# A change to a kernel

A Trainium2 kernel in raw Bass. Each change is traced through the code before it is run; then its result is given, and at the end why.

## The inputs

From the reference program:

~~~python
kernel_name = 'mk_gnn_ffn_d1_gnn_r8_74b079'
~~~

The reference program's inputs, by name, type and shape:

~~~text
x: float32 [1250, 512]
src: int32 [21250]
dst: int32 [21250]
edge_attr_64: float32 [21250, 64]
L0_gnn_W_e: float32 [64, 512]
L0_gnn_b_e: float32 [512]
L0_gnn_W1: float32 [512, 1024]
L0_gnn_b1: float32 [1024]
L0_gnn_g1: float32 [1024]
L0_gnn_beta1: float32 [1024]
L0_gnn_W2: float32 [1024, 512]
L0_gnn_b2: float32 [512]
L0_gnn_g2: float32 [512]
L0_gnn_beta2: float32 [512]
L0_gnn_eps: float32 []
L0_ffn_gate_weight: float32 [512, 16]
L0_ffn_w1: float32 [16, 512, 512]
L0_ffn_b1: float32 [16, 512]
L0_ffn_w2: float32 [16, 512, 512]
L0_ffn_b2: float32 [16, 512]
~~~

## The kernel

This version passes the check below. Parts that the changes do not touch are left out, as marked.

~~~python
from contextlib import ExitStack
import concourse.bass as bass
from concourse import mybir
ALU = mybir.AluOpType
ACT = mybir.ActivationFunctionType
AX = mybir.AxisListType
F32 = mybir.dt.float32
F16 = mybir.dt.float16
I32 = mybir.dt.int32
U32 = mybir.dt.uint32
INPUTS = ["x", "src", "dst", "edge_attr_64", "L0_gnn_W_e", "L0_gnn_b_e", "L0_gnn_W1", "L0_gnn_b1", "L0_gnn_g1",
          "L0_gnn_beta1", "L0_gnn_W2", "L0_gnn_b2", "L0_gnn_g2", "L0_gnn_beta2", "L0_gnn_eps",
          "L0_ffn_gate_weight", "L0_ffn_w1", "L0_ffn_b1", "L0_ffn_w2", "L0_ffn_b2"]
def gnn_ffn_kernel(nc, x, src, dst, edge_attr, W_e, b_e, W1, b1, g1, beta1, W2, b2, g2, beta2, eps,
                   gate_w, fw1, fb1, fw2, fb2, out):
    N, H = x.shape
    E, ED = edge_attr.shape
    P = 125
    NT = N // P
    HK = H // 128
    J = 5
    SB = E // (P * J)
    XG = 2
    WIN = 64
    NWIN = -(-N // WIN)
    NPAD = N + WIN
    H2 = W1.shape[1]
    F1 = H2 // 128
    EX = gate_w.shape[1]
    K = N // EX * 2
    KH = K // 2
    LN_EPS = BN_EPS = 1e-5
    W_SCALE = 64.0
    CH = [(0, 375), (375, 375), (750, 500)]
    ZC = 250
    ZPARTS = 3
    ZSTEPS = 8
    ZHEAD = SB - ZPARTS * ZSTEPS
    YC = [(0, 250), (250, 375), (625, 625)]
    SOON = 5
    BITS = 30
    DIGIT = 3
    ROUNDS = 5
    LANES = 1 << DIGIT
    FAR = 1000.0
    A_SCALE = 1024.0
    E_SCALE = 8.0
    RING = 4
    CREDIT = RING * J
    XR = 4
    YR = 3
    RH = 6
# ... lines 53 to 59 left out
    SPRAY = ((0, 112), (112, P))
# ... lines 61 to 66 left out
    with ExitStack() as ctx:
        def sb(name, shape, dt):
            return ctx.enter_context(nc.sbuf_tensor(name, shape, dt))
        def sem(name):
            return ctx.enter_context(nc.semaphore(name))
        bank = [ctx.enter_context(nc.psum_tensor(f"bank{i}", [128, 512], F32)) for i in range(8)]
        node_rows = nc.dram_tensor("node_rows", (N, H), F32).ap()
        token_rows = nc.dram_tensor("token_rows", (N, H), F32).ap()
        def part(j):
            return j // 2
        def edges_landed(w, i):
            slot = i % SB % RING
            uses = SB // RING + (slot < SB % RING)
            return slot, w * (32 * uses) + (32 * uses + 32 if i >= SB else i // RING * 32 + 32)
        def rows_landed(w, i, j):
            n = 1 + (part(j) < 2)
            uses = SB // RING + (i % RING < SB % RING)
            return w * (16 * n * uses) + (i // RING + 1) * (16 * n)
        xs_home = sb("xs_home", [128, NT * H], F32)
        xs = xs_home[0:P, :].rearrange("p (t h) -> p t h", t=NT)
        rows_z2 = sb("rows_z2", [128, NT * H], F32)
        aggT = sb("aggT", [128, HK, NPAD], F32)
        big = sb("big", [128, 2 * 2 * J * H], F32)
# ... lines 90 to 95 left out
        def edge_take(parts, words):
            nonlocal edge_words
            edge_words += words
            return edge_home[0:parts, edge_words - words:edge_words]
# ... lines 100 to 120 left out
        n_out = sb("n_out", [P, 1], F32)
        early = sb("early", [SB, 1], F32)
        n_pass_f = sb("n_pass_f", [1, 1], F32)
        n_pass_i = sb("n_pass_i", [1, 1], I32)
        diff = sb("diff", [128, 128], F32)
        ident = sb("ident", [128, 128], F32)
        ident16 = sb("ident16", [128, 128], F16)
        before16 = sb("before16", [128, 128], F16)
        ones = sb("ones", [128, 128], F32)
        ones16 = sb("ones16", [128, 128], F16)
        zeros = sb("zeros", [128, 256], F32)
        iota_win = sb("iota_win", [P, WIN], F32)
        iota_slot = sb("iota_slot", [P, K], F16)
        eps1 = sb("eps1", [128, 1], F32)
        idle = sb("idle", [128, 12], F32)
        stats = sb("stats", [P, NT, 6], F32)
        mean_var = sb("mean_var", [P, NT, 2], F32)
        rstd = sb("rstd", [P, NT], F32)
        shift_mean = sb("shift_mean", [P, NT], F32)
        std = sb("std", [P, NT], F32)
        vecA = sb("vecA", [3 * F1 + 3 * HK, 128], F32)
        vecB = sb("vecB", [2 * EX * HK, 128], F32)
        colA = sb("colA", [128, 3 * F1 + 3 * HK], F32)
        colB = sb("colB", [128, 2 * EX * HK], F32)
        st1 = sb("st1", [128, F1, 1 + ZPARTS, 6], F32)
        mv1 = sb("mv1", [128, F1, 2], F32)
        st2 = sb("st2", [128, HK, 3, 6], F32)
        mv2 = sb("mv2", [128, HK, 2], F32)
        bn_sd = sb("bn_sd", [128, 2, F1], F32)
        bn_rs = sb("bn_rs", [128, 2, F1], F32)
        bn_sc = sb("bn_sc", [128, 2, F1], F32)
        bn_ms = sb("bn_ms", [128, 2, F1], F32)
        bn_bi = sb("bn_bi", [128, 2, F1], F32)
        gate_s = sb("gate_s", [128, HK, EX], F32)
        gate16 = sb("gate16", [128, HK, 2, EX], F16)
        logits = sb("logits", [P, NT, EX], F32)
        lmax = sb("lmax", [P, NT], F32)
# ... lines 158 to 191 left out
        def row(r, j):
            return rows[:, r * J + j, :] if r < 2 else late_rows[r - 2][:, j, :]
# ... lines 194 to 196 left out
        def take(parts, words):
            nonlocal o
            o += words
            return big[0:parts, o - words:o]
# ... lines 201 to 220 left out
        def z1_of(f, n0, nn):
            return z1_parts[f][:, n0:n0 + nn] if n0 < ZPARTS * ZC else z1T[:, f, n0:n0 + nn]
        def h1_16(f, n0, nn):
            return z1T[:, f, n0:n0 + nn].bitcast(F16).rearrange("p (w n) -> p w n", w=2)
# ... lines 225 to 231 left out
        be_high = pair16[0][bias_rows, 1, 1, 0:H]
        be_scaled = pair16[0][bias_rows, 1, 1, H:3 * H].bitcast(F32)
        ends = [pair16[i][0:SB, 0, 0, :].bitcast(I32)[:, 0:P * J] for i in range(2)]
        ends_f = [pair16[i][0:SB, 0, 1, :].bitcast(F32)[:, 0:P * J] for i in range(2)]
        wide = aggT[:].rearrange("p k n -> p (k n)")
        e_raw = [raw[0][:], raw[1][:], edge_home[:, 0:2 * HK * H].rearrange("p (m w) -> p m w", m=2)]
        e_raw += [pair16[0][:].rearrange("p w a h -> p (w a h)").bitcast(F32).rearrange("p (m w) -> p m w", m=2)]
        e_raw += [home[:, 0:2 * HK * H].rearrange("p (m w) -> p m w", m=2) for home in (xs_home, wide)]
        e32 = [home.rearrange("p m (k f) -> p m k f", k=HK) for home in e_raw]
        down16 = [pair16[1][:, b, :, :] for b in range(2)]
        xn2 = aggT[0:P, :, :].rearrange("p k n -> p (k n)")[:, 0:NT * H].rearrange("p (t h) -> p t h", t=NT)
        x16T = big[:, NT * H:NT * H + NT * HK * P].bitcast(F16).rearrange("p (t w k n) -> p t w k n", t=NT, w=2, n=P)
        affT = z2T[:, 0, :]
        at_least = z2T[:, 1, :]
        logitsT = rows_z2[0:2 * EX, 2 * N + NT * 128:3 * N + NT * 128]
        assert 3 * N + NT * 128 <= NT * H
        aff_lanes = rows_z2[0:P, 2 * N:2 * N + NT * 128].rearrange("p (t e l) -> p t e l", t=NT, e=EX)
        picked = bank[1][0:KH, 320:326]
        b1c, g1c, be1c = (colA[:, i * F1:(i + 1) * F1] for i in range(3))
        b2c, g2c, be2c = (colA[:, 3 * F1 + i * HK:3 * F1 + (i + 1) * HK] for i in range(3))
        x_in = [sem(f"x_in{g}") for g in range(NT // XG)]; dst_in = sem("dst_in"); src_in = sem("src_in"); params_in = sem("params_in"); vec_in = sem("vec_in")
        w1_in = sem("w1_in"); w2_in = sem("w2_in");
        iotas = sem("iotas"); consts = sem("consts")
        mv_ready = sem("mv_ready"); hot_clear = sem("hot_clear"); std_ready = sem("std_ready"); xn_ready = sem("xn_ready")
        be_hi = sem("be_hi"); norm_ready = sem("norm_ready"); tab_out = sem("tab_out")
        xt_ps = sem("xt_ps"); xt_sb = [sem(f"xt_sb{i}") for i in range(2)]; eps_ready = sem("eps_ready");
        ends_f_ready = sem("ends_f_ready"); ends_ps = sem("ends_ps"); src_i_ready = sem("src_i_ready"); base_ready = sem("base_ready"); pass_step = sem("pass_step"); base_ps = sem("base_ps")
        out_count = sem("out_count"); out_ps = sem("out_ps"); pass_ready = sem("pass_ready")
        vec_ps = sem("vec_ps"); We_ready = sem("We_ready"); zero_ps = sem("zero_ps")
        dve_step = sem("dve_step"); We_hi_ready = sem("We_hi_ready")
        edge_in = [sem(f"edge_in{r}") for r in range(RING)]
        row_in = [[sem(f"row_in{r}{c}") for c in "abc"] for r in range(RING)]
        edge_hi = sem("edge_hi"); edge_lo = sem("edge_lo"); edge_tr = sem("edge_tr"); edge_cp = sem("edge_cp")
        edge_ps = sem("edge_ps"); row_used = sem("row_used"); msg_ready = sem("msg_ready"); folded = sem("folded")
        rel_ready = sem("rel_ready"); acc_done = sem("acc_done"); sum_out = sem("sum_out"); sum_turned = sem("sum_turned")
        pool_turn = sem("pool_turn"); agg_ready = sem("agg_ready")
        z1_ps = sem("z1_ps"); z1_sb = sem("z1_sb"); part_hi = sem("part_hi"); part_lo = sem("part_lo"); part_ps = sem("part_ps"); part_sb = sem("part_sb"); bn1_mv = sem("bn1_mv"); bn1_sd = sem("bn1_sd")
        bn1_ready = sem("bn1_ready"); h1_ready = sem("h1_ready")
        z2_ps = sem("z2_ps"); z2_sb = sem("z2_sb"); bn2_mv = sem("bn2_mv"); bn2_sd = sem("bn2_sd")
        bn2_ready = sem("bn2_ready"); y_ready = sem("y_ready"); y_ps = sem("y_ps"); x2_ready = sem("x2_ready")
        xn2_ready = sem("xn2_ready")
        rows_out = sem("rows_out"); x2_out = sem("x2_out"); xt2_ps = sem("xt2_ps"); xt2_hi = sem("xt2_hi"); xt2_sb = sem("xt2_sb"); logitT_ps = sem("logitT_ps"); logitT_sb = sem("logitT_sb")
        logit_ps = sem("logit_ps"); lsub_ready = sem("lsub_ready"); exp_ready = sem("exp_ready")
        search = sem("search"); aff_ready = sem("aff_ready"); affT_ps = sem("affT_ps"); affT_ready = sem("affT_ready")
        kept = sem("kept"); kth_ps = sem("kth_ps"); count_ps = sem("count_ps")
        above_ready = sem("above_ready"); above_ps = sem("above_ps"); taken_ready = sem("taken_ready")
        taken_ps = sem("taken_ps");
        pick_ready = sem("pick_ready"); pick_ps = sem("pick_ps"); idx_ready = sem("idx_ready")
        xg_in = [sem(f"xg_in{b}") for b in range(XR)]
        ew_in = [[sem(f"ew_in{b}{m}") for m in range(2)] for b in range(RH)]
        W1_hi = sem("W1_hi"); W1_lo = sem("W1_lo"); W2_hi = sem("W2_hi"); W2_lo = sem("W2_lo")
        gate_hi = sem("gate_hi"); gate_lo = sem("gate_lo"); h_hi = sem("h_hi"); h_lo = sem("h_lo")
        h1_hi = sem("h1_hi"); h1_lo = sem("h1_lo")
        gelu_ready = sem("gelu_ready"); h_high = sem("h_high"); h_low = sem("h_low"); down_hi = sem("down_hi"); down_lo = sem("down_lo")
        gat_step = sem("gat_step"); gat_ready = sem("gat_ready")
        xT_ps = sem("xT_ps"); xT_sb = sem("xT_sb"); h_ps = sem("h_ps")
        yT_ps = sem("yT_ps"); yT_sb = sem("yT_sb"); yt_ps = sem("yt_ps"); yw_ready = [sem(f"yw_ready{a}") for a in range(2)]; scattered = sem("scattered")
        y_out = [sem(f"y_out{b}") for b in range(2)]
        block = ctx.enter_context(nc.Block())
        @block.sync
        def _(sp):
            for g in range(NT // XG):
                for r0, r1 in SPRAY:
                    sp.dma_start(xs[r0:r1, g * XG:(g + 1) * XG, :],
                                 x_t[r0:r1, g * XG:(g + 1) * XG, :]).then_inc(x_in[g], 16)
            def load_edges(i):
                for r0, r1 in SPRAY:
                    sp.dma_start(edge[i % RING][r0:r1].rearrange("p j c -> p (j c)"), ea_t[i, r0:r1, :]
                                 ).then_inc(edge_in[i % RING], 16)
# ... lines 301 to 305 left out
            for g in range(NT // XG):
                sp.wait_ge(xn_ready, (g + 1) * XG)
                for r0, r1 in SPRAY:
                    sp.dma_start(by_tile(node_rows)[r0:r1, g * XG:(g + 1) * XG, :],
                                 xn[r0:r1, g * XG:(g + 1) * XG, :]).then_inc(tab_out, 16)
            load_edges(1)
            o = 0
# ... lines 313 to 328 left out
            def load_expert(e, m):
                w = (fw1_t, fw2_t)[m]
                sp.dma_start(e_raw[e % RH][:, m, :].rearrange("p (k f) -> p k f", k=HK), w[e]
                             ).then_inc(ew_in[e % RH][m], 16)
            def reload(e):
                sp.wait_ge(h_ps, (e - RH) * HK + HK)
                load_expert(e, 0)
                sp.wait_ge(down_lo, (e - RH + 1) * HK)
                load_expert(e, 1)
# ... lines 338 to 350 left out
            for g in range(NT // XG):
                for r0, r1 in SPRAY:
                    sp.dma_start(xs[r0:r1, g * XG:(g + 1) * XG, :],
                                 x_t[r0:r1, g * XG:(g + 1) * XG, :]).then_inc(x_in[g], 16)
            for m in range(2):
                load_expert(1, m)
            for g in range(NT // XG):
                sp.wait_ge(x2_ready, (g + 1) * XG)
                for r0, r1 in SPRAY:
                    sp.dma_start(out_t[r0:r1, g * XG:(g + 1) * XG, :],
                                 xs[r0:r1, g * XG:(g + 1) * XG, :]).then_inc(x2_out, 16)
            for t in range(0, NT, XG):
                sp.wait_ge(xn2_ready, t + XG)
                for r0, r1 in SPRAY:
                    sp.dma_start(by_tile(token_rows)[r0:r1, t:t + XG, :], xn2[r0:r1, t:t + XG, :]).then_inc(rows_out, 16)
            sp.wait_ge(x2_out, 16 * NT)
            for m in range(2):
# ... lines 368 to 407 left out
            def gather(e):
                pool.wait_ge(idx_ready, e + 1)
                if e >= XR:
                    pool.wait_ge(xT_ps, (e - XR) * 2 + 2)
                pool.sem_inc(pool_turn, 1)
                for a in range(2):
                    pool.indirect_dma_start(xg[e % XR][:, a, :], None, token_rows,
                                            bass.IndirectOffsetOnAxis(idx[:, e, a:a + 1], 0)
                                            ).then_inc(xg_in[e % XR], 16)
            def scatter(e):
                pool.wait_ge(yw_ready[0], e + 1)
                pool.wait_ge(yw_ready[1], e + 1)
                pool.sem_inc(pool_turn, 1)
                for a in range(2):
                    pool.indirect_dma_start(out, bass.IndirectOffsetOnAxis(idx[:, e, a:a + 1], 0),
                                            yw[e % YR][:, a, :], None, compute_op=ALU.add
                                            ).then_inc(y_out[e % 2], 16)
            def scatter_end(e):
                pool.wait_ge(y_out[e % 2], e // 2 * 32 + 32)
                pool.sem_inc(scattered, 1)
# ... lines 428 to 442 left out
        def _(act):
# ... lines 444 to 446 left out
            def load_table(func):
                act.activation(idle[:, loads[0]:loads[0] + 1], ones[:, 0:1], func)
                loads[0] += 1
# ... lines 450 to 452 left out
            def deviations(g):
                act.wait_ge(mv_ready, g + 1)
                act.activation(std[:, g * XG:(g + 1) * XG], mean_var[:, g * XG:(g + 1) * XG, 1], ACT.Sqrt,
                               bias=LN_EPS).then_inc(std_ready, 1)
            def normalise(g):
                act.wait_ge(norm_ready, g + 1)
                for t in range(g * XG, (g + 1) * XG):
                    act.activation(xn[:, t, :], xs[:, t, :], ACT.Identity, scale=rstd[:, t:t + 1],
                                   bias=shift_mean[:, t:t + 1]).then_inc(xn_ready, 1)
# ... lines 462 to 477 left out
            def edge_columns(b):
                turned = bank[5][:].bitcast(F16)[:, 0:J * 128].rearrange("p (j c) -> p j c", j=J)
                act.activation(edge_T[b][:, :, 0:P], turned[:, :, 0:P], ACT.Copy)
                act.activation(edge_hi_T[b][0:ED, :, 0:P], turned[0:ED, :, 0:P], ACT.Copy).then_inc(edge_cp, 1)
# ... lines 482 to 485 left out
            act.wait_ge(vec_in, 16 * 9)
            act.activation(gate16[:, :, 0, :], gate_s[:], ACT.Copy, scale=W_SCALE).then_inc(gate_hi, 1)
            act.wait_ge(pass_ready, 1)
            n_pass = act.value_load(n_pass_i[0:1, 0:1], min_val=1, max_val=2 + NWIN)
            def sum_copy(n, b):
                act.wait_ge(folded, n * J + 2 * J)
                act.wait_ge(sum_turned, n + 1)
                act.activation(fold_sum[:], bank[6 + b][:, 0:H // 2], ACT.Copy, scale=1.0 / E_SCALE).then_inc(sum_out, 1)
            def W1_high(k):
                act.activation(W1_16[:, 0, k, :], W1_32[:, k, :], ACT.Copy, scale=W_SCALE).then_inc(W1_hi, 1)
            def part_high(w, c):
                act.wait_ge(acc_done, w * SB + (c * ZSTEPS + ZHEAD))
                act.activation(part16[:, 0, :, :], aggT[:, :, c * ZC:(c + 1) * ZC], ACT.Copy).then_inc(part_hi, 1)
            def part_copy(w, q, b):
                c, f = divmod(q, F1)
                act.wait_ge(part_ps, w * (ZPARTS * F1) + (q + 1))
                act.activation(z1_parts[f][:, c * ZC:(c + 1) * ZC], bank[6 + b][:, H // 2:H // 2 + ZC], ACT.Identity,
                               scale=1.0 / W_SCALE, bias=b1c[:, f:f + 1]).then_inc(part_sb, 1)
            def step(w, i):
                n, b = w * SB + i, i % 2
# ... lines 506 to 529 left out
            def add_bias_1(f):
                n0, nn = CH[2]
                act.wait_ge(z1_ps, f + 1)
                act.activation(z1T[:, f, n0:n0 + nn], bank[f][:, 0:nn], ACT.Identity,
                               scale=1.0 / W_SCALE, bias=b1c[:, f:f + 1]).then_inc(z1_sb, 1)
            def W2_high(f):
                act.activation(W2_16[:, 0, f, :], W2_raw[:, f * H:(f + 1) * H], ACT.Copy,
                               scale=W_SCALE).then_inc(W2_hi, 1)
            def bn1_deviations(i):
                f0, f1 = (0, SOON) if i == 0 else (SOON, F1)
                act.wait_ge(bn1_mv, i + 1)
                act.activation(bn_sd[:, 0, f0:f1], mv1[:, f0:f1, 1], ACT.Sqrt, bias=BN_EPS).then_inc(bn1_sd, 1)
            def silu_1(q):
                (n0, nn), f = CH[q // F1], q % F1
                act.wait_ge(bn1_ready, 1 if f < SOON else 2)
                if q >= 4:
                    act.wait_ge(h1_lo, q - 3)
                act.activation(silu[q % 4][:, 0:nn], z1_of(f, n0, nn), ACT.Silu,
                               scale=bn_sc[:, 0, f:f + 1], bias=bn_bi[:, 0, f:f + 1]).then_inc(h1_ready, 1)
            n0, nn = CH[2]
            act.wait_ge(agg_ready, 1)
# ... lines 551 to 564 left out
            silu_1(2)
            silu_1(3)
            add_bias_1(SOON + 2)
            load_table(ACT.Sqrt)
            bn1_deviations(1)
            load_table(ACT.Silu)
            for q in range(4, 3 * F1):
                silu_1(q)
            load_table(ACT.Sqrt)
            act.wait_ge(bn2_mv, 1)
            act.activation(bn_sd[:, 1, 0:HK], mv2[:, :, 1], ACT.Sqrt, bias=BN_EPS).then_inc(bn2_sd, 1)
            load_table(ACT.Silu)
            act.wait_ge(bn2_ready, 1)
            for n0, nn in YC:
                for f in range(HK):
                    act.activation(z2T[:, f, n0:n0 + nn], z2T[:, f, n0:n0 + nn], ACT.Silu,
                                   scale=bn_sc[:, 1, f:f + 1], bias=bn_bi[:, 1, f:f + 1]).then_inc(y_ready, 1)
            load_table(ACT.Sqrt)
            def deviations_2(g):
                act.wait_ge(mv_ready, NT // XG + g + 1)
                act.activation(std[:, g * NT // 2:(g + 1) * NT // 2],
                               mean_var[:, g * NT // 2:(g + 1) * NT // 2, 1], ACT.Sqrt,
                               bias=LN_EPS).then_inc(std_ready, 1)
            def logits_copy(c):
                cols = slice(c * 4 * P, min((c + 1) * 4, NT) * P)
                act.wait_ge(logitT_ps, c + 1)
                act.activation(logitsT[:, cols], bank[3 + c][0:2 * EX, 0:cols.stop - cols.start],
                               ACT.Copy).then_inc(logitT_sb, 1)
            deviations_2(0)
            for t in range(NT):
                act.wait_ge(xt2_ps, t + 1)
                act.activation(x16T[:, t, 0, :, :], bank[t % 3][:, 0:HK * P].rearrange("p (k n) -> p k n", k=HK),
                               ACT.Copy).then_inc(xt2_hi, 1)
                if t == 3:
                    deviations_2(1)
            for c in range(3):
                logits_copy(c)
            load_table(ACT.Exp)
            act.wait_ge(lsub_ready, 1)
            act.activation(lexp[:], lsub[:], ACT.Exp, scale=1.0 / W_SCALE).then_inc(exp_ready, 1)
            load_table(ACT.Gelu_apprx_tanh)
            act.wait_ge(affT_ps, 1)
            for c, n in ((1, 4), (2, 2)):
                act.activation(affT[:, c * 4 * P:(c * 4 + n) * P], bank[c][:, 0:n * P],
                               ACT.Copy).then_inc(affT_ready, 1)
            def columns(e):
                act.wait_ge(xT_ps, e * 2 + 2)
                act.activation(xT[e % 2][:, :, 0:KH], bank[0][:, 0:HK * KH].rearrange("p (k c) -> p k c", k=HK),
                               ACT.Copy).then_inc(xT_sb, 1)
            def gelu(e, half):
                act.wait_ge(h_ps, e * HK + half * 2 + 2)
                for f in (half * 2, half * 2 + 1):
                    act.activation(h32[e % 2][:, f, :], bank[2 + half][:, f % 2 * K:(f % 2 + 1) * K],
                                   ACT.Gelu_apprx_tanh,
                                   bias=colB[:, e * HK + f:e * HK + f + 1]).then_inc(gelu_ready, 1)
                act.wait_ge(gelu_ready, e * HK + half * 2 + 2)
                act.activation(hT[e % 2][:, 0, half * 2:half * 2 + 2, :], h32[e % 2][:, half * 2:half * 2 + 2, :],
                               ACT.Copy).then_inc(h_high, 1)
            def down_high(e):
                act.wait_ge(ew_in[e % RH][1], e // RH * 16 + 16)
                if e >= 2:
                    act.wait_ge(yT_ps, (e - 1) * HK)
                for c in range(HK):
                    cols = slice(c * H, (c + 1) * H)
                    act.activation(down16[e % 2][:, 0, cols], e_raw[e % RH][:, 1, cols], ACT.Copy,
                                   scale=W_SCALE).then_inc(down_hi, 1)
            def weigh(e):
                if e >= YR:
                    act.wait_ge(scattered, e - YR + 1)
                act.wait_ge(gat_ready, e + 1)
                act.wait_ge(yt_ps, e * 2 + 2)
                act.activation(yw[e % YR][:, 1, :], bank[7][0:KH, :], ACT.Copy,
                               scale=gat[:, e, 1:2]).then_inc(yw_ready[1], 1)
            def expert(e):
                gelu(e, 0)
# ... lines 640 to 645 left out
                for d in range(HK):
                    act.wait_ge(yT_ps, e * HK + d // 2 * 2 + 2)
                    act.activation(yT[e % 2][:, d, :], bank[4 + d // 2][:, d % 2 * K:(d % 2 + 1) * K], ACT.Identity,
                                   scale=1.0 / W_SCALE,
                                   bias=colB[:, e * HK + EX * HK + d:e * HK + EX * HK + d + 1]).then_inc(yT_sb, 1)
            down_high(0)
            columns(0)
# ... lines 653 to 656 left out
        def _(dve):
            steps = [0]
            def then(ins):
                steps[0] += 1
                ins.then_inc(dve_step, 1)
                dve.wait_ge(dve_step, steps[0])
            def layernorm_stats(source, ready, g, between=None):
                tiles = range(g * NT // 2, (g + 1) * NT // 2)
                for t in tiles:
                    if between:
                        between(t)
                    last = dve.bn_stats(stats[:, t, :], source[:, t, :])
                then(last)
                for t in tiles:
                    last = dve.bn_aggr(mean_var[:, t, :], stats[:, t, :])
                last.then_inc(ready, 1)
            def layernorm_rows(source, to, ready, g):
                t0, t1 = g * NT // 2, (g + 1) * NT // 2
                dve.wait_ge(std_ready, NT // XG + g + 1)
                then(dve.reciprocal(rstd[:, t0:t1], std[:, t0:t1]))
                for t in range(t0, t1):
                    dve.tensor_scalar(to[:, t, :], source[:, t, :], mean_var[:, t, 0:1], rstd[:, t:t + 1],
                                      ALU.subtract, ALU.mult).then_inc(ready, 1)
            dve.memset(ones[:], 1.0).then_inc(consts, 1)
            dve.memset(ones16[:], 1.0).then_inc(consts, 1)
            dve.memset(zeros[:], 0.0).then_inc(consts, 1)
            dve.wait_ge(iotas, 1)
            dve.tensor_scalar(ident[:], diff[:], 0.0, None, ALU.is_equal).then_inc(consts, 1)
            dve.tensor_scalar(ident16[:], diff[:], 0.0, None, ALU.is_equal).then_inc(consts, 1)
            def by_lane(bk):
                return bk[0:P, 0:J * SB].rearrange("p (j s) -> p s j", j=J)
            def statistics(g):
                tiles = range(g * XG, (g + 1) * XG)
                dve.wait_ge(x_in[g], 32)
                for t in tiles:
                    last = dve.bn_stats(stats[:, t, :], xs[:, t, :])
                then(last)
                for t in tiles:
                    last = dve.bn_aggr(mean_var[:, t, :], stats[:, t, :])
                last.then_inc(mv_ready, 1)
            def norm_terms(g):
                cols = slice(g * XG, (g + 1) * XG)
                dve.wait_ge(std_ready, g + 1)
                then(dve.reciprocal(rstd[:, cols], std[:, cols]))
                dve.scalar_tensor_tensor(out=shift_mean[:, cols], in0=mean_var[:, cols, 0], scalar=-1.0,
                                         in1=rstd[:, cols], op0=ALU.mult, op1=ALU.mult).then_inc(norm_ready, 1)
            dve.wait_ge(src_in, 32)
            dve.tensor_copy(ends_f[1], ends[1]).then_inc(ends_f_ready, 1)
# ... lines 705 to 766 left out
            def node_columns(t):
                dve.wait_ge(xt_ps, t + 1)
                dve.tensor_scalar(aggT[:, :, t * P:(t + 1) * P],
                                  bank[t % 2][:, 0:HK * P].rearrange("p (k n) -> p k n", k=HK),
                                  eps1[:, 0:1], None, ALU.mult).then_inc(xt_sb[1], 1)
            def edge_low(i):
                dve.wait_ge(edge_hi, i + 1)
                dve.tensor_tensor(edge_hl[i][:, :, 1, :], edge[i], edge_hl[i][:, :, 0, :],
                                  ALU.subtract).then_inc(edge_lo, 1)
# ... lines 776 to 802 left out
            def accumulate(k, b):
                base = dve.value_load(base_i[0:1, bass.ds(k + 1, 1)], min_val=0, max_val=N - 1)
                window = aggT[:, :, bass.ds(base, WIN)]
                window = window.rearrange("p (a k) n -> p a k n", a=2)
                return dve.tensor_tensor(window, bank[6 + b][:, 0:HK * WIN]
                                         .rearrange("p (k a n) -> p a k n", k=HK // 2, a=2), window, ALU.add)
            def W1_low(w, k):
                dve.wait_ge(W1_hi, w * HK + (k + 1))
                dve.scalar_tensor_tensor(out=W1_16[:, 1, k, :], in0=W1_32[:, k, :], scalar=W_SCALE,
                                         in1=W1_16[:, 0, k, :], op0=ALU.mult, op1=ALU.subtract).then_inc(W1_lo, 1)
            def part_low(w, c):
                dve.wait_ge(part_hi, w * ZPARTS + (c + 1))
                dve.tensor_tensor(part16[:, 1, :, :], aggT[:, :, c * ZC:(c + 1) * ZC], part16[:, 0, :, :],
                                  ALU.subtract).then_inc(part_lo, 1)
            def part_statistics(w, q):
                c, f = divmod(q, F1)
                dve.wait_ge(part_sb, w * (ZPARTS * F1) + (q + 3))
                dve.bn_stats(st1[:, f, c, :], z1_parts[f][:, c * ZC:(c + 1) * ZC])
            def step(w, i):
# ... lines 822 to 830 left out
                for j in range(J):
                    dve.wait_ge(edge_ps, n * J + j + 1)
                    dve.wait_ge(row_in[i % RING][part(j)], rows_landed(w, i, j))
                    dve.scalar_tensor_tensor(out=bank[j][0:P, :], in0=row(i % RING, j), scalar=E_SCALE,
                                             in1=bank[j][0:P, :], op0=ALU.mult, op1=ALU.add).then_inc(row_used, 1)
                dve.wait_ge(sum_turned, n + 2)
                dve.wait_ge(acc_done, n + 1)
# ... lines 838 to 855 left out
            def W2_low(f):
                dve.wait_ge(W2_hi, f + 1)
                dve.scalar_tensor_tensor(out=W2_16[:, 1, f, :], in0=W2_raw[:, f * H:(f + 1) * H],
                                         scalar=W_SCALE, in1=W2_16[:, 0, f, :], op0=ALU.mult,
                                         op1=ALU.subtract).then_inc(W2_lo, 1)
            def z1_statistics(f):
                n0, nn = CH[2]
                dve.wait_ge(z1_sb, f + 1)
                then(dve.bn_stats(st1[:, f, ZPARTS, :], z1T[:, f, n0:n0 + nn]))
                last = dve.bn_aggr(mv1[:, f, :], st1[:, f, :, :].rearrange("p c s -> p (c s)"))
                if f in (SOON - 1, F1 - 1):
                    last.then_inc(bn1_mv, 1)
            def coefficients(i, k0, k, mv, g, beta, sd_sem, landed, ready):
                dve.wait_ge(sd_sem, landed)
                then(dve.reciprocal(bn_rs[:, i, k0:k], bn_sd[:, i, k0:k]))
                then(dve.tensor_tensor(bn_sc[:, i, k0:k], bn_rs[:, i, k0:k], g[:, k0:k], ALU.mult))
                then(dve.tensor_tensor(bn_ms[:, i, k0:k], bn_sc[:, i, k0:k], mv[:, k0:k, 0], ALU.mult))
                dve.tensor_tensor(bn_bi[:, i, k0:k], beta[:, k0:k], bn_ms[:, i, k0:k], ALU.subtract).then_inc(ready, 1)
            def split_h1(c, f0=0, f1=F1):
                n0, nn = CH[c]
                for f in range(f0, f1):
                    q = c * F1 + f
                    v = h1_16(f, n0, nn)
                    dve.wait_ge(h1_ready, q + 1)
                    dve.tensor_copy(v[:, 0, :], silu[q % 4][:, 0:nn]).then_inc(h1_hi, 1)
                    dve.wait_ge(h1_hi, q + 1)
                    dve.tensor_tensor(v[:, 1, :], silu[q % 4][:, 0:nn], v[:, 0, :], ALU.subtract).then_inc(h1_lo, 1)
            def bias_2(c):
                n0, nn = CH[c]
                for d in range(HK):
                    q = c * HK + d
                    dve.wait_ge(z2_ps, q + 1)
                    dve.tensor_scalar(z2T[:, d, n0:n0 + nn], bank[q % 8][:, 0:nn], 1.0 / W_SCALE, b2c[:, d:d + 1],
                                      ALU.mult, ALU.add).then_inc(z2_sb, 1)
                    dve.wait_ge(z2_sb, q + 1)
                    last = dve.bn_stats(st2[:, d, c, :], z2T[:, d, n0:n0 + nn])
# ... lines 892 to 901 left out
            coefficients(0, 0, SOON, mv1, g1c, be1c, bn1_sd, 1, bn1_ready)
            W2_low(2 + SOON)
            z1_statistics(SOON)
            split_h1(0, 0, 2)
            z1_statistics(SOON + 1)
            split_h1(0, 2, 4)
            z1_statistics(SOON + 2)
            coefficients(0, SOON, F1, mv1, g1c, be1c, bn1_sd, 2, bn1_ready)
            split_h1(0, 4, F1)
            split_h1(1)
            bias_2(0)
            split_h1(2)
            bias_2(1)
            bias_2(2).then_inc(bn2_mv, 1)
            coefficients(1, 0, HK, mv2, g2c, be2c, bn2_sd, 1, bn2_ready)
            def add_x(t):
                dve.wait_ge(x_in[t // XG], 64)
                dve.wait_ge(y_ps, t + 1)
                dve.tensor_tensor(xs[:, t, :], xs[:, t, :], bank[t % 8][0:P, :], ALU.add).then_inc(x2_ready, 1)
            def add_ahead(t):
                add_x(t + 1)
                dve.wait_ge(x2_ready, t + 1)
            add_x(0)
            layernorm_stats(xs, mv_ready, 0, between=add_ahead)
            for t in range(NT // 2 + 1, NT):
                add_x(t)
            layernorm_rows(xs, xn2, xn2_ready, 0)
            def x16T_low(t):
                dve.wait_ge(xt2_hi, t + 1)
                dve.tensor_tensor(x16T[:, t, 1, :, :], bank[t % 3][:, 0:HK * P].rearrange("p (k n) -> p k n", k=HK),
                                  x16T[:, t, 0, :, :], ALU.subtract).then_inc(xt2_sb, 1)
            def first_lows(t):
                for i in {7: (0, 1), 9: (2,)}.get(t, ()):
                    x16T_low(i)
            dve.wait_ge(x2_ready, NT)
            layernorm_stats(xs, mv_ready, 1, between=first_lows)
            x16T_low(3)
            layernorm_rows(xs, xn2, xn2_ready, 1)
            for t in range(4, NT):
                x16T_low(t)
            dve.wait_ge(logit_ps, 1)
            parts = bank[7][0:P, 0:NT * 2 * EX].rearrange("p (t w e) -> p t w e", t=NT, w=2)
            then(dve.tensor_copy(logits[:], parts[:, :, 1, :]))
            then(dve.tensor_tensor(logits[:], parts[:, :, 0, :], logits[:], ALU.add))
            then(dve.tensor_reduce(lmax[:], logits[:], AX.X, ALU.max))
            dve.tensor_tensor(lsub[:], logits[:], lmax[:].unsqueeze(2).to_broadcast([P, NT, EX]),
                              ALU.subtract).then_inc(lsub_ready, 1)
            dve.wait_ge(exp_ready, 1)
            then(dve.tensor_reduce(lsum[:], lexp[:], AX.X, ALU.add))
            then(dve.reciprocal(linv[:], lsum[:]))
            then(dve.tensor_tensor(aff[:], lexp[:], linv[:].unsqueeze(2).to_broadcast([P, NT, EX]), ALU.mult))
            dve.tensor_copy(aff_lanes, aff[:].unsqueeze(3).to_broadcast([P, NT, EX, LANES])).then_inc(aff_ready, 1)
            dve.memset(place[:], BITS - DIGIT)
            then(dve.memset(kth_bits[:], 0))
            dve.tensor_copy(tok_aff[:, :, :, 0], tok[:].unsqueeze(2).to_broadcast([P, NT, EX]))
            then(dve.tensor_scalar(tok_aff[:, :, :, 1], aff[:], A_SCALE, None, ALU.mult))
# ... lines 958 to 962 left out
            with dve.Fori(0, BITS // DIGIT // ROUNDS) as turn:
              for u in range(ROUNDS):
# ... lines 965 to 969 left out
                dve.wait_ge(search, i * 6 + 2)
                dve.tensor_scalar(keep[:], reached[:], float(K), None, ALU.is_ge).then_inc(kept, 1)
                dve.tensor_scalar(lane_bits[:], lane_bits[:], DIGIT, None,
                                  ALU.logical_shift_right).then_inc(search, 1)
                dve.wait_ge(count_ps, i + 1)
                dve.tensor_scalar(digit[:], bank[3][:, 0:1], -1.0, None, ALU.add).then_inc(search, 1)
                dve.wait_ge(search, i * 6 + 4)
                dve.scalar_tensor_tensor(out=kth_bits[:], in0=digit[:], scalar=place[:, 0:1], in1=kth_bits[:],
                                         op0=ALU.logical_shift_left, op1=ALU.bitwise_or).then_inc(search, 1)
                dve.tensor_scalar(place[:], place[:], -float(DIGIT), None, ALU.add).then_inc(search, 1)
                dve.wait_ge(search, i * 6 + 6)
            dve.wait_ge(kth_ps, 1)
            then(dve.tensor_copy(kth[:], bank[3][0:P, 128:256].rearrange("p (e l) -> p e l", l=LANES)[:, :, 0]))
            def per_token(v):
                return v.unsqueeze(1).to_broadcast([P, NT, EX])
# ... lines 985 to 992 left out
            then(dve.tensor_tensor(taken_eq[:], fits[:], equal[:], ALU.mult))
            dve.tensor_tensor(taken[:], above[:], taken_eq[:], ALU.add).then_inc(taken_ready, 1)
            dve.wait_ge(taken_ps, 1)
            then(dve.scalar_tensor_tensor(out=slot[:].rearrange("p e t -> p t e"), in0=taken[:], scalar=-FAR,
                                          in1=before[1], op0=ALU.mult, op1=ALU.add))
            def choose(e):
                if e >= 2:
                    dve.wait_ge(pick_ps, e - 1)
                for t in range(NT):
                    last = dve.tensor_scalar(pick[e % 2][:, t, :], iota_slot[:], slot[:, e, t:t + 1],
                                             None, ALU.is_equal)
                last.then_inc(pick_ready, 1)
            def indices(e):
                dve.wait_ge(pick_ps, e + 1)
                v = picked.rearrange("p (a c) -> p a c", a=2)
                dve.tensor_scalar(gat_high[e % 2][:], v[:, :, 1], 1.0 / A_SCALE, None, ALU.mult).then_inc(gat_step, 1)
                dve.wait_ge(gat_step, e + 1)
                dve.scalar_tensor_tensor(out=gat[:, e, :], in0=v[:, :, 2], scalar=1.0 / A_SCALE, in1=gat_high[e % 2][:],
                                         op0=ALU.mult, op1=ALU.add).then_inc(gat_ready, 1)
                dve.tensor_copy(idx[:, e, :], v[:, :, 0]).then_inc(idx_ready, 1)
            def columns(e):
                dve.wait_ge(xT_ps, e * 2 + 1)
                dve.tensor_copy(xT[e % 2][:, :, KH:K], bank[1][:, 0:HK * KH].rearrange("p (k c) -> p k c", k=HK)
                                ).then_inc(xT_sb, 1)
            def weigh(e):
                if e >= YR:
                    dve.wait_ge(scattered, e - YR + 1)
                dve.wait_ge(gat_ready, e + 1)
                dve.wait_ge(yt_ps, e * 2 + 1)
                dve.tensor_scalar(yw[e % YR][:, 0, :], bank[6][0:KH, :], gat[:, e, 0:1], None,
                                  ALU.mult).then_inc(yw_ready[0], 1)
            def low_h(e, half):
                b, f = e % 2, slice(half * 2, half * 2 + 2)
                dve.wait_ge(h_high, e * 2 + half + 1)
                dve.tensor_tensor(hT[b][:, 1, f, :], h32[b][:, f, :], hT[b][:, 0, f, :],
                                  ALU.subtract).then_inc(h_low, 1)
            def down_low(e):
                for c in range(HK):
                    cols = slice(c * H, (c + 1) * H)
                    dve.wait_ge(down_hi, e * HK + c + 1)
                    dve.scalar_tensor_tensor(out=down16[e % 2][:, 1, cols], in0=e_raw[e % RH][:, 1, cols],
                                             scalar=W_SCALE, in1=down16[e % 2][:, 0, cols],
                                             op0=ALU.mult, op1=ALU.subtract).then_inc(down_lo, 1)
            def expert(e):
                if e + 3 < EX:
# ... lines 1038 to 1071 left out
            def node_transposes(t):
                pe.wait_ge(xn_ready, t + 1)
                if t >= 2:
                    pe.wait_ge(xt_sb[t % 2], t // 2)
                for k in range(HK):
                    last = pe.transpose(bank[t % 2][:, k * P:(k + 1) * P], xn[:, t, k * 128:(k + 1) * 128],
                                        ident[0:P, 0:P])
                last.then_inc(xt_ps, 1)
# ... lines 1080 to 1085 left out
            def edge_transposes(m, b):
                pe.wait_ge(edge_lo, m + 2)
                for j in range(J):
                    last = pe.transpose(bank[5][:].bitcast(F16)[:, j * 128:j * 128 + P],
                                        edge_hl[b][:, j, :, :].rearrange("p a c -> p (a c)"),
                                        ident16[0:P, 0:P])
                last.then_inc(edge_tr, 1)
# ... lines 1093 to 1105 left out
            def fold(j, b):
                for a in range(2):
                    last = pe.matmul(bank[6 + b][a * WIN:(a + 1) * WIN, 0:H // 2], onehot[b][:, j, :],
                                     msg[:, b * J + j, a * (H // 2):(a + 1) * (H // 2)],
                                     start=(j == 0), stop=(j == J - 1), skip_group_check=True)
                last.then_inc(folded, 1)
            def turn_sum(n, b):
                pe.wait_ge(sum_out, n + 1)
                for k in range(HK // 2):
                    last = pe.transpose(bank[6 + b][:, k * 128:(k + 1) * 128], fold_sum[:, k * 128:(k + 1) * 128],
                                        ident[:])
                last.then_inc(sum_turned, 1)
            def edge_product(j, b):
                pe.matmul(bank[j][0:P, :], edge_T[b][:, j, 0:P], We_hi[:], start=True, stop=False,
                          skip_group_check=True)
                pe.matmul(bank[j][0:P, :], edge_hi_T[b][:, j, 0:P], We_lo[0:ED + 2, :], start=False, stop=True,
                          skip_group_check=True).then_inc(edge_ps, 1)
            def product(bk, n, weights, values, begin=True, end=True):
                for p, (i, j) in enumerate(((0, 0), (0, 1), (1, 0))):
                    for k in range(n):
                        last = pe.matmul(bk, weights(i, k), values(j, k), start=(begin and p == k == 0),
                                         stop=(end and p == 2 and k == n - 1), skip_group_check=True)
                return last
            def part_product(w, q, b):
                c, f = divmod(q, F1)
                if f == 0:
                    pe.wait_ge(W1_lo, w * HK + HK)
                    pe.wait_ge(part_lo, w * ZPARTS + (c + 1))
                pe.wait_ge(part_sb, w * (ZPARTS * F1) + (q + 1))
                product(bank[6 + b][:, H // 2:H // 2 + ZC], HK, lambda i, k: W1_16[:, i, k, f * 128:(f + 1) * 128],
                        lambda j, k: part16[:, j, k, :]).then_inc(part_ps, 1)
# ... lines 1137 to 1204 left out
            def logit(t):
                pe.wait_ge(xt2_sb, t + 1)
                bk = bank[3 + t // 4][:, t % 4 * P:(t % 4 + 1) * P]
                for k in range(HK):
                    pe.matmul(bk[0:2 * EX, :], gate16[:, k, :, :].rearrange("p w e -> p (w e)"), x16T[:, t, 0, k, :],
                              start=(k == 0), stop=False, skip_group_check=True)
                for k in range(HK):
                    last = pe.matmul(bk[0:EX, :], gate16[:, k, 0, :], x16T[:, t, 1, k, :],
                                     start=False, stop=(k == HK - 1), skip_group_check=True)
                if t % 4 == 3 or t == NT - 1:
                    last.then_inc(logitT_ps, 1)
            def row_transposes(t):
                pe.wait_ge(xn2_ready, t + 1)
                if t >= 3:
                    pe.wait_ge(xt2_sb, t - 2)
                for k in range(HK):
                    last = pe.transpose(bank[t % 3][:, k * P:(k + 1) * P], xn2[:, t, k * 128:(k + 1) * 128],
                                        ident[0:P, 0:P])
                last.then_inc(xt2_ps, 1)
# ... lines 1224 to 1234 left out
            def tally(mask, dst_bank):
                return pe.matmul(dst_bank[0:P, 0:NT * EX], ones16[0:P, 0:P],
                                 mask[:].rearrange("p t e -> p (t e)"), start=True, stop=True)
# ... lines 1238 to 1250 left out
            def running_count(mask, bk):
                last = pe.matmul(bk[0:P, 0:NT * EX], before16[0:P, 0:P], mask[:].rearrange("p t e -> p (t e)"),
                                 start=True, stop=False, skip_group_check=True)
                for t in range(NT - 1):
                    left = NT - 1 - t
                    last = pe.matmul(bk[0:P, (t + 1) * EX:NT * EX], ones16[0:P, 0:P],
                                     mask[:, t:t + 1, :].to_broadcast([P, left, EX]),
                                     start=False, stop=(t == NT - 2), skip_group_check=True)
                return last
# ... lines 1260 to 1264 left out
            def pick_tokens(e):
                pe.wait_ge(pick_ready, e + 1)
                if e >= 1:
                    pe.wait_ge(idx_ready, e)
                for a in range(2):
                    for t in range(NT):
                        last = pe.matmul(picked[:, 3 * a:3 * a + 3], pick[e % 2][:, t, a * KH:(a + 1) * KH],
                                         tok_aff[:, t, e, :], start=(t == 0), stop=(t == NT - 1))
                last.then_inc(pick_ps, 1)
            def turn_rows(e):
                pe.wait_ge(xg_in[e % XR], e // XR * 32 + 32)
                pe.wait_ge(idx_ready, min(e + 3, EX))
                for a in (1, 0):
                    for k in range(HK):
                        last = pe.transpose(bank[a][:, k * KH:(k + 1) * KH],
                                            xg[e % XR][:, a, k * 128:(k + 1) * 128], ident[0:KH, 0:KH])
                    last.then_inc(xT_ps, 1)
            def up(e, half):
                if half == 0:
                    pe.wait_ge(xT_sb, e * 2 + 2)
                    pe.wait_ge(ew_in[e % RH][0], e // RH * 16 + 16)
                for f in range(half * 2, half * 2 + 2):
                    for k in range(HK):
                        last = pe.matmul(bank[2 + half][:, f % 2 * K:(f % 2 + 1) * K],
                                         e32[e % RH][:, 0, k, f * 128:(f + 1) * 128], xT[e % 2][:, k, :],
                                         start=(k == 0), stop=(k == HK - 1), skip_group_check=True)
                    last.then_inc(h_ps, 1)
# ... lines 1292 to 1305 left out
            def turn_back(e):
                pe.wait_ge(yT_sb, e * HK + HK)
                for a in range(2):
                    if e >= 1:
                        pe.wait_ge(yw_ready[a], e)
                    for k in range(HK):
                        last = pe.transpose(bank[6 + a][0:KH, k * 128:(k + 1) * 128],
                                            yT[e % 2][:, k, a * KH:(a + 1) * KH], ident[:])
                    last.then_inc(yt_ps, 1)
            def expert(e):
                up(e, 0)
                if e + 3 < EX:
                    pick_tokens(e + 3)
                if e >= 1:
                    turn_back(e - 1)
                up(e, 1)
                if e + 1 < EX:
                    turn_rows(e + 1)
                down(e)
# ... lines 1325 to 1330 left out
def run_steps(eng, n_pass, steps, step):
    with eng.Fori(0, n_pass) as w:
        for i in range(steps):
            step(w, i)
def kernel(**inputs):
# ... lines 1336 to 1340 left out
    for name in INPUTS:
# ... lines 1342 to 1345 left out
        args.append(nc.dram_tensor(f"in_{name}", a.shape, mybir.dt.from_np(a.dtype), kind="ExternalInput").ap())
    out = nc.dram_tensor("out_0", inputs["x"].shape, F32, kind="ExternalOutput").ap()
# ... lines 1348 to 1351 left out
~~~

## The check

Each version is built for the chip and then run in the instruction-level simulator with its race detector on. The run must end, and the outputs must be finite and agree with the reference within bounds. A version can fail by a data race, a semaphore race, a deadlock, NaN or inf, wrong values, a read of memory that it has not written, or a refusal by the build. The simulator fills memory that was never written with NaN and refuses most reads of bytes that still belong to an earlier tile. The race detector takes semaphore waits and drains, with what follows from them, as order. Queue order serves between TensorE's matmuls and transposes, except in the row-tile case below; on another engine it does not order a compute instruction's write after an earlier compute instruction's read, whatever the distance. It also counts as data races, when nothing orders them, two engines on one PSUM bank and 32-partition quadrant, reads included; two matmuls from different row tiles of one tiling mode into one bank and quadrant; and two Pool instructions in which different Q7 cores both read or both write the same 16 partitions, the cores being counted from each operand's start partition. A wait on an engine's compute instruction covers its earlier compute instructions. Most reads of SBUF or PSUM bytes last written under another tensor's name are refused, padding included.

## Change 1, to the kernel above

~~~diff
--- before.py
+++ after.py
@@ -136,6 +136,9 @@
         stats = sb("stats", [P, NT, 6], F32)
         mean_var = sb("mean_var", [P, NT, 2], F32)
         rstd = sb("rstd", [P, NT], F32)
+        row_sum = sb("row_sum", [P, NT], F32)
+        mean_neg = sb("mean_neg", [P, NT], F32)
+        square_sum = sb("square_sum", [P, NT], F32)
         shift_mean = sb("shift_mean", [P, NT], F32)
         std = sb("std", [P, NT], F32)
         vecA = sb("vecA", [3 * F1 + 3 * HK, 128], F32)
@@ -247,6 +250,7 @@
         assert 3 * N + NT * 128 <= NT * H
         aff_lanes = rows_z2[0:P, 2 * N:2 * N + NT * 128].rearrange("p (t e l) -> p t e l", t=NT, e=EX)
         picked = bank[1][0:KH, 320:326]
+        idle_rows = big[0:P, 0:NT * H].rearrange("p (t h) -> p t h", t=NT)
         b1c, g1c, be1c = (colA[:, i * F1:(i + 1) * F1] for i in range(3))
         b2c, g2c, be2c = (colA[:, 3 * F1 + i * HK:3 * F1 + (i + 1) * HK] for i in range(3))
         x_in = [sem(f"x_in{g}") for g in range(NT // XG)]; dst_in = sem("dst_in"); src_in = sem("src_in"); params_in = sem("params_in"); vec_in = sem("vec_in")
@@ -269,7 +273,7 @@
         bn1_ready = sem("bn1_ready"); h1_ready = sem("h1_ready")
         z2_ps = sem("z2_ps"); z2_sb = sem("z2_sb"); bn2_mv = sem("bn2_mv"); bn2_sd = sem("bn2_sd")
         bn2_ready = sem("bn2_ready"); y_ready = sem("y_ready"); y_ps = sem("y_ps"); x2_ready = sem("x2_ready")
-        xn2_ready = sem("xn2_ready")
+        xn2_ready = sem("xn2_ready"); squared = sem("squared")
         rows_out = sem("rows_out"); x2_out = sem("x2_out"); xt2_ps = sem("xt2_ps"); xt2_hi = sem("xt2_hi"); xt2_sb = sem("xt2_sb"); logitT_ps = sem("logitT_ps"); logitT_sb = sem("logitT_sb")
         logit_ps = sem("logit_ps"); lsub_ready = sem("lsub_ready"); exp_ready = sem("exp_ready")
         search = sem("search"); aff_ready = sem("aff_ready"); affT_ps = sem("affT_ps"); affT_ready = sem("affT_ready")
@@ -580,23 +584,30 @@
                     act.activation(z2T[:, f, n0:n0 + nn], z2T[:, f, n0:n0 + nn], ACT.Silu,
                                    scale=bn_sc[:, 1, f:f + 1], bias=bn_bi[:, 1, f:f + 1]).then_inc(y_ready, 1)
             load_table(ACT.Sqrt)
+            def squares(t):
+                act.wait_ge(mv_ready, NT // XG + (0, 0, 1, 1, 1, 2, 2, 3, 3, 3)[t] + 1)
+                act.activation(idle_rows[:, t, :], xs[:, t, :], ACT.Square, bias=mean_neg[:, t:t + 1],
+                               accum_out=square_sum[:, t:t + 1]).then_inc(squared, 1)
             def deviations_2(g):
-                act.wait_ge(mv_ready, NT // XG + g + 1)
-                act.activation(std[:, g * NT // 2:(g + 1) * NT // 2],
-                               mean_var[:, g * NT // 2:(g + 1) * NT // 2, 1], ACT.Sqrt,
-                               bias=LN_EPS).then_inc(std_ready, 1)
+                t0, t1 = g * NT // 2, (g + 1) * NT // 2
+                act.wait_ge(squared, t1)
+                act.activation(std[:, t0:t1], square_sum[:, t0:t1], ACT.Sqrt, bias=LN_EPS,
+                               scale=1.0 / H).then_inc(std_ready, 1)
             def logits_copy(c):
                 cols = slice(c * 4 * P, min((c + 1) * 4, NT) * P)
                 act.wait_ge(logitT_ps, c + 1)
                 act.activation(logitsT[:, cols], bank[3 + c][0:2 * EX, 0:cols.stop - cols.start],
                                ACT.Copy).then_inc(logitT_sb, 1)
+            for t in range(NT // 2):
+                squares(t)
             deviations_2(0)
+            for t in range(NT // 2, NT):
+                squares(t)
+            deviations_2(1)
             for t in range(NT):
                 act.wait_ge(xt2_ps, t + 1)
                 act.activation(x16T[:, t, 0, :, :], bank[t % 3][:, 0:HK * P].rearrange("p (k n) -> p k n", k=HK),
                                ACT.Copy).then_inc(xt2_hi, 1)
-                if t == 3:
-                    deviations_2(1)
             for c in range(3):
                 logits_copy(c)
             load_table(ACT.Exp)
@@ -917,26 +928,39 @@
             def add_x(t):
                 dve.wait_ge(x_in[t // XG], 64)
                 dve.wait_ge(y_ps, t + 1)
-                dve.tensor_tensor(xs[:, t, :], xs[:, t, :], bank[t % 8][0:P, :], ALU.add).then_inc(x2_ready, 1)
-            def add_ahead(t):
-                add_x(t + 1)
-                dve.wait_ge(x2_ready, t + 1)
-            add_x(0)
-            layernorm_stats(xs, mv_ready, 0, between=add_ahead)
-            for t in range(NT // 2 + 1, NT):
-                add_x(t)
-            layernorm_rows(xs, xn2, xn2_ready, 0)
+                dve.scalar_tensor_tensor(out=xs[:, t, :], in0=bank[t % 8][0:P, :], scalar=1.0, in1=xs[:, t, :],
+                                         op0=ALU.mult, op1=ALU.add, accum_out=row_sum[:, t:t + 1]).then_inc(x2_ready, 1)
+            def means(t0, t1):
+                dve.wait_ge(x2_ready, t1)
+                dve.tensor_scalar(mean_neg[:, t0:t1], row_sum[:, t0:t1], -1.0 / H, None, ALU.mult).then_inc(mv_ready, 1)
+            def rows_2(g):
+                t0, t1 = g * NT // 2, (g + 1) * NT // 2
+                dve.wait_ge(std_ready, NT // XG + g + 1)
+                then(dve.reciprocal(rstd[:, t0:t1], std[:, t0:t1]))
+                for t in range(t0, t1):
+                    dve.tensor_scalar(xn2[:, t, :], xs[:, t, :], mean_neg[:, t:t + 1], rstd[:, t:t + 1],
+                                      ALU.add, ALU.mult).then_inc(xn2_ready, 1)
             def x16T_low(t):
                 dve.wait_ge(xt2_hi, t + 1)
                 dve.tensor_tensor(x16T[:, t, 1, :, :], bank[t % 3][:, 0:HK * P].rearrange("p (k n) -> p k n", k=HK),
                                   x16T[:, t, 0, :, :], ALU.subtract).then_inc(xt2_sb, 1)
-            def first_lows(t):
-                for i in {7: (0, 1), 9: (2,)}.get(t, ()):
-                    x16T_low(i)
-            dve.wait_ge(x2_ready, NT)
-            layernorm_stats(xs, mv_ready, 1, between=first_lows)
+            for t in range(NT // 2):
+                add_x(t)
+                if t in (1, NT // 2 - 1):
+                    means((0, 2)[t > 1], t + 1)
+            add_x(5)
+            add_x(6)
+            means(5, 7)
+            add_x(7)
+            rows_2(0)
+            add_x(8)
+            add_x(9)
+            means(7, NT)
+            x16T_low(0)
+            x16T_low(1)
+            x16T_low(2)
             x16T_low(3)
-            layernorm_rows(xs, xn2, xn2_ready, 1)
+            rows_2(1)
             for t in range(4, NT):
                 x16T_low(t)
             dve.wait_ge(logit_ps, 1)
~~~

### Trace

1. Hunks in order.
- Three [P, NT] F32 SBUF tensors are added: `row_sum`, `mean_neg`, `square_sum`.
- `idle_rows` is added, a view of `big[0:P, 0:NT*H]`.
- Semaphore `squared` is added.
- ACT: `squares(t)` writes `idle_rows` and `square_sum`. `deviations_2` now reads `square_sum`, and both calls move ahead of the x16T copy loop.
- DVE: `add_x` becomes a `scalar_tensor_tensor` from `bank[t % 8]` with `accum_out`. `means` and `rows_2` replace `layernorm_stats` and `layernorm_rows`. The order of `add_x`, rows and `x16T_low` changes.
- The PE and SP programs are untouched.

2. Sizes. `bank[t][:, 0:HK*P]` and the H-wide banks fit H=512 and HK=4. N=1250 gives NT=10, and with EX=16, K=156. The three tensors add 120 bytes per partition, so no space sum is warranted.

3. Does `idle_rows` collide with `x16T`? `big` has 2\*2\*5\*512 = 10240 words. `idle_rows` is words 0 to 5119. `x16T` starts at `NT * H` = 5120 and takes 10\*4\*125 = 5000 words. They are disjoint.

4. What else is in the first half of `big`? The `take` lines are left out, so not every tenant is known. Any earlier tenant from the z1/h1 phase is consumed by PE before y. `squares(0)` waits for `mv_ready` 6, which DVE gives after waiting `y_ps`. Experts' buffers come later, behind `idx_ready`. `raw[0][:]` and `pair16[0][:]` are indexed like whole tensors rather than `take` views. Nothing printed shows a live tenant.

5. `mv_ready` values. Phase one gives 5 (`statistics`, one per group). Then `means(0,2)` at t=1 gives 6, `means(2,5)` at t=4 gives 7, `means(5,7)` gives 8 and `means(7,NT)` gives 9. `squares` waits 5 + (0,0,1,1,1,2,2,3,3,3)[t] + 1: t=0 needs 6, t=4 needs 7, t=5 needs 8, t=9 needs 9. Each matches the `means` that covers its column.

6. Could ACT and DVE deadlock? `rows_2(0)` waits `std_ready` 6, from `deviations_2(0)`, which waits `squared` 5, needing `mv_ready` 7. That is issued before `rows_2(0)`. `rows_2(1)` waits 7, needing `squared` 10 and `mv_ready` 9, issued before it. Between them stand `x16T_low(0..3)`, waiting `xt2_hi` 1 to 4. ACT copies those after `deviations_2(1)`, which needs only `mv_ready` 9, already given. PE's `row_transposes(3)` waits `xt2_sb` 1, from `x16T_low(0)`. `xn2_ready` reaches 5 in `rows_2(0)`, so transposes 0 to 3 can run. No cycle appears.

7. Operand legality. `add_x` reads PSUM through in0 and SBUF through in1. The Trainium skill's PSUM page allows a VectorE instruction at most one tensor input from PSUM, and there is one. `square_sum` comes from ACT's accumulator along the free dimension, a documented output. What the DVE `accum_out` folds is a builder matter: a sum of the op1 result is the evident intention, and no printed line contradicts it. Arithmetic: `mean_neg` = -sum/H; Square with that bias; sqrt(sum/H + eps); (x + mean_neg)\*rstd. This is a correct layer norm.

8. Same-engine hazards. `means` waits `x2_ready` t1 before reading `row_sum`. `rows_2(0)` reads `mean_neg` columns 0 to 4 after `std_ready` 6, which follows ACT's wait on `mv_ready` 7. `deviations_2` waits its own `squared`. `reciprocal` is wrapped by `then`. These close.

9. Is `xs` overwritten while ACT reads it? SP later reloads expert storage only after `xn2_ready` reaches 10. That follows `std_ready` 7 and so all ten squares.

10. PSUM occupancy under the new order. `add_x(t)` reads `bank[t % 8][0:P, :]`. Tile 8 is therefore in bank 0 and tile 9 in bank 1. `row_transposes(t)` writes `bank[t % 3]`: t=0 writes bank 0, t=1 writes bank 1. Its waits are `pe.wait_ge(xn2_ready, t + 1)` and, only for t >= 3, `xt2_sb`. What used to hold transpose 0 off until tile 8 was read?

11. Before the change, DVE ran all `add_x` calls (up to `range(NT // 2 + 1, NT)`, thus 9) and only then `layernorm_rows(xs, xn2, xn2_ready, 0)`. The first `xn2_ready` thus came behind the reads of banks 0 and 1, and the PE wait covered them.

12. After the change the DVE order is `add_x(7)`, `rows_2(0)`, `add_x(8)`, `add_x(9)`. `rows_2(0)` raises `xn2_ready` to 1 at its first row, with rows 1 to 4 and then `add_x(8)` still to come.

13. Follow PE. The y products for tiles 8 and 9 need banks 0 and 1 freed by `add_x(0)` and `add_x(1)`, long done. PE can finish them during `rows_2(0)`. It then meets `row_transposes(0)`: `xn2_ready` >= 1 is true, and t < 3 asks nothing else. Four transposes overwrite bank 0 columns 0 to 499, while DVE has not executed `add_x(8)`, which reads bank 0 columns 0 to 511. The same holds for `row_transposes(1)`, with `xn2_ready` 2, against `add_x(9)` in bank 1.

14. Does another printed wait order them? `add_x(8)` waits `y_ps` 9, which orders it after the product but not before the transpose. An order for PE after the read could come, for example, through `x2_ready` 9 or a later `xn2_ready`; transpose 0 waits neither. The calling loop is in left-out lines (1137 to 1204, 1224 to 1234); a further wait there on `x2_ready` is possible but was unnecessary with the old order.

15. Consequence. A TensorE write and a VectorE read share bank 0 and quadrants 0 to 3, unordered. The PSUM page calls two engines on one bank and quadrant at once a collision, whatever the address. If the transpose lands first, tile 8 also gets transposed rows in place of y, giving wrong values, but the detector meets the unordered pair first.

16. The other bank uses: transpose 2 writes bank 2, whose tile 2 was read by `add_x(2)` before `rows_2(0)`, so it closes. Transposes 3 and 4 wait `xt2_sb` 1 and 2, which come from `x16T_low` after `add_x(9)`, so they close.

17. Weighing: counts, arithmetic and the scratch region hold on the printed lines. The moved `rows_2(0)` releases PE to overwrite banks 0 and 1 before `add_x(8)` and `add_x(9)` read them. The forecast is a data race on PSUM, with an unseen PE wait on `x2_ready` the main way out.

Verdict before the run: it fails with a data race (chance of passing: 14 in 100).

### Result

The version failed with a data race.

~~~text
PsumBankConflict: PSUM bank conflict (core 0): PE WRITE(bank0) and the earlier DVE READ(bank0) both use PSUM bank 0, partitions 0-31, and nothing orders them: the earlier instruction is DVE instruction #579 and engine PE is only synchronized with DVE instructions through #574.
Prior Instruction I-6824 : DVE TensorScalarPtr wait:S[y_ps]>=9 out=[dt.float32@xs_home_set+4096:[[5120, 125], [1, 512]], dt.float32@row_sum_set+8:[[10, 125], [1, 1]]] in=[dt.float32@bank0_set:[[512, 125], [1, 512]], 1, dt.float32@xs_home_set+4096:[[5120, 125], [1, 512]]] op0=AluOpType.mult reverse0=False op1=AluOpType.add reverse1=False apply_transpose=False is_tensor_scalar_addr=False is_scalar_tensor_tensor=True is_tensor_tensor_scan=False negate_second_output=False  update:S[x2_ready]++1
Current Instruction I-10002 :  PE Matmult wait:S[xn2_ready]>=1 out=[dt.float32@bank0_set:[[512, 128], [1, 125]]] in=[dt.float32@ident_set:[[128, 125], [1, 125]], dt.float32@aggT_set:[[5256, 125], [1, 128]]] start_tensor_calc=True stop_tensor_calc=True is_transpose=True tile_size=(128, 128) tile_position=(0, 0) 
~~~

## Trying a fix

Steps 10 to 14 found this fault. I-6824, waiting `y_ps` 9, is `add_x(8)` reading bank0; I-10002, waiting `xn2_ready` 1, is transpose 0. A repair owes `row_transposes` 0 and 1 waits on `x2_ready` 9 and 10, which keep the early `rows_2(0)`.

~~~diff
--- before.py
+++ after.py
@@ -1240,4 +1240,6 @@
             def row_transposes(t):
                 pe.wait_ge(xn2_ready, t + 1)
+                if t + 8 < NT:
+                    pe.wait_ge(x2_ready, t + 9)
                 if t >= 3:
                     pe.wait_ge(xt2_sb, t - 2)
~~~

Only `add_x` raises `x2_ready`, so 9 and 10 cover the reads of banks 0 and 1. Later transposes already follow `add_x(9)` or read a bank freed before `rows_2(0)`. No deadlock should arise: the old order already demanded all y products before `xn2_ready` 1. The remaining risks are a hidden tenant of `idle_rows` in the left-out `take` lines, and what the DVE `accum_out` sums. Both look smaller than the evidence for this repair. Chance of passing: 82 in 100.

The patched version passed the check.

The run confirms that the two waits leave no race or deadlock and that the values agree; the patched version was not run on a chip. It is a cure. It gives up the overlap of transposes 0 and 1 with the rest of `rows_2(0)`. The wait for tile 9 was not tested alone. The forecast's "read a bank freed" is false: transpose 2 writes bank 2. No other printed place needs mending.

## Why change 1 failed

The rule that decides is in the PSUM page of the Trainium skill: two engines on one bank and quadrant must be ordered. Before the change each `add_x` preceded `layernorm_rows(xs, xn2, xn2_ready, 0)`. A wait on an engine's compute instruction covers its earlier compute instructions, so `xn2_ready` also meant that banks 0 and 1 had been read. A chip would be exposed too: an overlap raises `PSUM_COLLISION` and spoils reads.

The trace in hindsight. The forecast was right, by the true cause. Steps 10 to 13 decided it. Two side remarks are false, and neither bears on the verdict. Step 1 says that both `deviations_2` calls move ahead of the copy loop, but `deviations_2(0)` already stood there and only `deviations_2(1)` moved. Step 4 puts the experts' buffers behind `idx_ready`, which holds for the gathered rows but not for the weights: SP issues `load_expert(1, m)` before its waits on `x2_ready`.

Step 14's doubt about an unseen PE wait in left-out lines is settled for bank 0 by the message, which shows PE synchronised only through the first row of `rows_2(0)`. Step 4 also rested on left-out `take` lines; the patched version keeps `idle_rows` as it was, so the check raised nothing there. Step 7 guessed at what the DVE `accum_out` sums; the patched version keeps it, and its values agreed in the simulator. The second pair, tile 9 in bank 1 against `row_transposes(1)`, was not named by the message and follows from the printed lines alone; the patched version orders it as well.

To carry over. When an instruction that raises a semaphore is moved ahead of others on its engine, list what each waiter took from the old order, including PSUM banks that the waiter overwrites but whose reads the semaphore was not named for.
